# A change to a kernel

A Trainium2 kernel in raw Bass. Each change is traced through the code before it is run; then its result is given, and at the end why.

## The inputs

From the reference program:

~~~python
kernel_name = 'mk_vit_tower_d1_tok_img1024_r4_8afc2c'
~~~

The reference program's inputs, by name, type and shape:

~~~text
x: float32 [64, 3, 96, 96]
L0_tok_ln1_w: float32 [768]
L0_tok_ln1_b: float32 [768]
L0_tok_lin_w: float32 [768, 256]
L0_tok_lin_b: float32 [256]
L0_tok_ln2_w: float32 [256]
L0_tok_ln2_b: float32 [256]
L0_tok_pos_embedding: float32 [1, 37, 256]
L0_tok_cls_token: float32 [1, 1, 256]
L0_attn_Wq: float32 [256, 256]
L0_attn_bq: float32 [256]
L0_attn_Wk: float32 [256, 256]
L0_attn_bk: float32 [256]
L0_attn_Wv: float32 [256, 256]
L0_attn_bv: float32 [256]
L0_attn_Wo: float32 [256, 256]
L0_attn_bo: float32 [256]
L0_ffn_Wg: float32 [256, 1024]
L0_ffn_bg: float32 [1024]
L0_ffn_Wu: float32 [256, 1024]
L0_ffn_bu: float32 [1024]
L0_ffn_Wd: float32 [1024, 256]
L0_ffn_bd: float32 [256]
L0_ffn_Wq: float32 [256, 512]
L0_ffn_keys: float32 [4, 64, 2, 64]
L0_ffn_down_embed: float32 [1024, 256]
L0_ffn_up_embed: float32 [1024, 256]
~~~

## The kernel

This version passes the check below. Parts that the changes do not touch are left out, as marked.

~~~python
from contextlib import ExitStack
import concourse.bass as bass
from concourse import mybir
F32 = mybir.dt.float32
F32R = mybir.dt.float32r
BF16 = mybir.dt.bfloat16
ALU = mybir.AluOpType
ACT = mybir.ActivationFunctionType
AX = mybir.AxisListType.X
B, CH, IMG, P = 64, 3, 96, 16
NP_ = (IMG // P) ** 2
S = NP_ + 1
PD = P * P * CH
D = 256
H, DK = 16, 16
G = 3
R = G * S
C = R + 1
NA = -(-B // G)
KP = PD // 128
KG = 2
KD = D // 128
HC = H // KD
HB = H // 4
QR = 32
NQ = 128 // QR
N = B * S
NB = -(-N // 128)
F = 1024
KF = F // 128
NP = -(-NB // 2)
HM = KF // 2
PW = 2 * 128
PH, NK, RET = 4, 64, 64
NE = 1024
XR = NE // NK
T8 = 8
EPS = 1e-5
NU = 2
BIG = 65536.0
def late(t, n):
    return not isinstance(t, int) or t >= n
def steps(engine, body, n, ahead, behind):
    first = -ahead
    lo = 4
    hi = n - ahead
    hi -= (hi - lo) % 2
    for t in range(first, lo):
        body(t // 2, t % 2, lambda k, t=t: 0 <= t + k < n)
    with engine.Fori(lo // 2, hi // 2) as j:
        for u in (0, 1):
            body(j, u, lambda k: True)
    for t in range(hi, n + behind):
        body(t // 2, t % 2, lambda k, t=t: 0 <= t + k < n)
def tile_at(j, u, k):
    q = u + k
    return 2 * j + q, j + q // 2, q % 2
def vit_tower(nc, I, out, h1_dram):
    with ExitStack() as ctx:
        def sb(name, shape, dt=F32):
            return ctx.enter_context(nc.sbuf_tensor(name, shape, dt))
        def sem(name):
            return ctx.enter_context(nc.semaphore(name))
        ident = sb("ident", [128, 128])
        parity = sb("parity", [128, 2])
        bq = sb("bq", [128, KD])
        bq_even_odd = sb("bq_even_odd", [128, KD, 2])
        bk = sb("bk", [128, KD])
        eps = sb("eps", [128, 1])
        mhalf = sb("mhalf", [128, 1])
        minus_one = sb("minus_one", [128, 1])
        wd_hi = sb("wd_hi", [128, KF, D], F32R)
        wd_lo = sb("wd_lo", [128, KF, D], F32R)
        bg = sb("bg", [128, KF])
        bu = sb("bu", [128, KF])
        simw_hi = sb("simw_hi", [128, KD, 2 * PH * NK], F32R)
        simw_lo = sb("simw_lo", [128, KD, 2 * PH * NK], F32R)
        h1 = sb("h1", [C, 2, D])
        w_lin = sem("w_lin")
        w_a = sem("w_a")
        w_sim = sem("w_sim")
        w_b = sem("w_b")
        w_b2 = sem("w_b2")
        w_b3 = sem("w_b3")
        const_f = sem("const_f")
        const_c = sem("const_c")
        mask_ready = sem("mask_ready")
        mask_moved = sem("mask_moved")
        rows_ps = sem("rows_ps")
        rows_ready = sem("rows_ready")
        spread_ps = sem("spread_ps")
        w_bias = sem("w_bias")
        bias_ready = sem("bias_ready")
        heads_ready = sem("heads_ready")
        fold_ready = sem("fold_ready")
        ones_ready = sem("ones_ready")
        centred = sem("centred")
        first_hi_ready = sem("first_hi_ready")
        first_lo_ready = sem("first_lo_ready")
        lin_hi_ready = sem("lin_hi_ready")
        lin_lo_ready = sem("lin_lo_ready")
        simw_hi_ready = sem("simw_hi_ready")
        pos_ready = sem("pos_ready")
        h1_stored = [sem("h1_stored0"), sem("h1_stored1")]
        h_loaded = [sem("h_loaded0"), sem("h_loaded1"), sem("h_loaded2"), sem("h_loaded3")]
        wide_hi = sem("wide_hi")
        wide_lo = sem("wide_lo")
        simw_ps = sem("simw_ps")
        simw_ready = sem("simw_ready")
        hx = sb("hx", [128, 4, D])
        stf = sb("stf", [128, 4, 6])
        mvf = sb("mvf", [128, 4, 2])
        vef = sb("vef", [128, 1])
        neg_mean = sb("neg_mean", [128, 1])
        rstdf = sb("rstdf", [128, 4])
        shift = sb("shift", [128, 4])
        hf = sb("hf", [128, 2, D])
        hfT_hi = sb("hfT_hi", [128, 2, KD, PW], F32R)
        hfT_lo = sb("hfT_lo", [128, 2, KD, PW], F32R)
        sims = sb("sims", [128, 2, 2, PH, NK])
# ... lines 121 to 125 left out
        with ExitStack() as cp:
            def sp_(name, shape, dt=F32):
                return cp.enter_context(nc.sbuf_tensor(name, shape, dt))
            lin_w = sp_("lin_w", [128, KP, D])
            lin_f = sp_("lin_f", [128, KP, D])
            mask_f = sp_("mask_f", [128, 2 * C + 2 * HB * C])
            wqf = sp_("wqf", [2 * RET, PH, D])
            keys = sp_("keys", [2 * RET, PH, NK])
            ln1_wb = sp_("ln1_wb", [128, KP, QR + 1])
            rows_sb = sp_("rows_sb", [QR + 1, D])
            ones_f = sp_("ones_f", [QR + 1, 128])
            first_hi = sp_("first_hi", [128, KP, D], F32R)
            first_lo = sp_("first_lo", [128, KP, D], F32R)
            colsum = sp_("colsum", [128, D])
            off = sp_("off", [C, D])
# ... lines 141 to 147 left out
        def ps(name, shape):
            return ctx.enter_context(nc.psum_tensor(name, shape, F32))
# ... lines 150 to 164 left out
        def width(p):
            return min(NB - 2 * p, 2) * 128
        def features(ps, p):
            return ps[:, :, :].rearrange("p b (m w) -> p (b m) w", m=2)[:, :, 0:width(p)]
# ... lines 169 to 180 left out
        def experts(pe, c):
            pe.wait_ge(q["lo_ready"], min((c + 1) // 2, NP - 1) + 1)
            if c:
                pe.wait_ge(q["silu_ready"], c)
            by_feature(pe, ps_e, down_hi, down_lo, c).then_inc(q["e_ps"], 1)
# ... lines 186 to 193 left out
        def gates_product(pe, c):
            if c:
                pe.wait_ge(q["gate_ready"], c)
            by_feature(pe, ps_g, wg_hi, wg_lo, c).then_inc(q["gate_ps"], 1)
        def hfT_bank(p):
            return ps_e[:, 0, :] if p else ps_m
        def transpose_pair(pe, p):
# ... lines 201 to 204 left out
            for k in range(KD):
                for t in tiles:
                    col = k * PW + t % 2 * 128
                    i = pe.transpose(hfT_bank(p)[:, col:col + 128], hf[:, t % 2, k * 128:(k + 1) * 128], ident[:, :])
            i.then_inc(q["hfT_ps"], 1)
        def similarities(pe, t):
# ... lines 211 to 221 left out
        def out_bank(t):
            return ps_m if t == NB - 1 else ps_out
        def by_k(ap, w):
            return ap.rearrange("p (k c) -> p k c", k=KD)[:, :, 0:w]
        def round_hfT(act, p):
            w = width(p)
            act.wait_ge(q["hfT_ps"], p + 1)
            if p >= 2:
                act.wait_ge(q["up_ps"], 2 * p - 2)
                act.wait_ge(q["gate_ps"], 2 * p - 2)
                act.wait_ge(q["e_ps"], 2 * p - 2)
                act.wait_ge(q["sim_ps"], 2 * p - 2)
            act.activation(hfT_hi[:, p % 2, :, 0:w], by_k(hfT_bank(p), w), ACT.Copy).then_inc(q["hi_ready"], 1)
        def split_hfT(dve, p):
            w = width(p)
            dve.wait_ge(q["hi_ready"], p + 1)
            dve.tensor_tensor(hfT_lo[:, p % 2, :, 0:w], by_k(hfT_bank(p), w), hfT_hi[:, p % 2, :, 0:w],
                              ALU.subtract).then_inc(q["lo_ready"], 1)
# ... lines 240 to 245 left out
        def stats(dve, t):
            dve.wait_ge(h_loaded[t % 4], 16 * (t // 4 + 1))
            if t >= 4:
                dve.wait_ge(q["mvf_ready"], t - 3)
            dve.bn_stats(stf[:, t % 4, :], hx[:, t % 4, :]).then_inc(q["stf_ready"], 1)
        def aggregate_f(dve, t):
            dve.wait_ge(q["stf_ready"], t + 1)
            if t >= 4:
                dve.wait_ge(q["shift_ready"], t - 3)
            dve.bn_aggr(mvf[:, t % 4, :], stf[:, t % 4, :]).then_inc(q["mvf_ready"], 1)
# ... lines 256 to 270 left out
        def norm_f(act, t):
            act.wait_ge(q["shift_ready"], t + 1)
            if t >= 2:
                act.wait_ge(q["hfT_ps"], t // 2)
            act.activation(hf[:, t % 2, :], hx[:, t % 4, :], ACT.Identity, bias=shift[:, t % 4:t % 4 + 1],
                           scale=rstdf[:, t % 4:t % 4 + 1]).then_inc(q["hf_ready"], 1)
        def top_keys(dve, t):
            dve.wait_ge(q["sims_ready"], t + 1)
            for p in range(2):
                for n in range(PH):
                    i = dve.max(top[:, p, n, :], sims[:, t % 2, p, n, :])
            i.then_inc(q["top_ready"], 1)
# ... lines 283 to 288 left out
        def best_pairs(dve, t):
            dve.wait_ge(q["grid_ready"], t + 1)
            for n in range(PH):
                i = dve.max(best[:, n, :], grid[:, n, :, :].rearrange("p a b -> p (a b)"))
            i.then_inc(q["best_ready"], 1)
        def relative(dve, t):
            dve.wait_ge(q["best_ready"], t + 1)
            dve.tensor_tensor(rel[:, :, :], best[:, :, :],
                              best[:, :, 0:1].to_broadcast([128, PH, T8]),
                              ALU.subtract).then_inc(q["rel_ready"], 1)
        with ExitStack() as ca:
            def sa(name, shape, dt=F32):
                return ca.enter_context(nc.sbuf_tensor(name, shape, dt))
            lin_hi = sa("lin_hi", [128, KP, D], F32R)
            lin_lo = sa("lin_lo", [128, KP, D], F32R)
            lin_bias = sa("lin_bias", [C, D])
            ln2_w = sa("ln2_w", [C, D])
# ... lines 306 to 321 left out
            xin = sa("xin", [C, 2, PD])
            xT = sa("xT", [128, 2, KP, C])
            st1 = sa("st1", [C, 2, 12])
            st2 = sa("st2", [C, 2, 6])
# ... lines 326 to 330 left out
            rstd = sa("rstd", [C, 3, 2])
            xT_hi = sa("xT_hi", [128, KP, C], F32R)
            xT_lo = sa("xT_lo", [128, KP, C], F32R)
            y = sa("y", [C, D])
            neg_mu3 = sa("neg_mu3", [C, 1])
# ... lines 336 to 350 left out
            x_loaded = [ctx.enter_context(nc.semaphore(f"x_loaded{u}")) for u in (0, 1)]
            xT_loaded = [ctx.enter_context(nc.semaphore(f"xT_loaded{u}")) for u in (0, 1)]
# ... lines 353 to 358 left out
            ve_ready = [ctx.enter_context(nc.semaphore(f"ve_ready{k}")) for k in range(3)]
            rstd1_ready = sem("rstd1_ready")
            mr_ready = sem("mr_ready")
            off_ready = sem("off_ready")
            colsum_ready = sem("colsum_ready")
            rstd2_ready = sem("rstd2_ready")
            rstd3_ready = sem("rstd3_ready")
            xT_hi_ready = sem("xT_hi_ready")
            xT_ready = sem("xT_ready")
            lin_ps = sem("lin_ps")
            y_ready = sem("y_ready")
            negmu3_ready = sem("negmu3_ready")
            shift3_ready = sem("shift3_ready")
            yw_ready = sem("yw_ready")
            h_ready = sem("h_ready")
            hb_ready = sem("hb_ready")
            hn_ready = sem("hn_ready")
            hnT_ps = sem("hnT_ps")
            hnT_ready = sem("hnT_ready")
            k_ps = sem("k_ps")
            q_ps = sem("q_ps")
            v_ps = sem("v_ps")
            k_ready = sem("k_ready")
            q_ready = sem("q_ready")
            mask_zero = sem("mask_zero")
            bqe_ready = sem("bqe_ready")
            v_ready = sem("v_ready")
            s_ps = sem("s_ps")
            max_ready = sem("max_ready")
            diag_ready = sem("diag_ready")
            st_ps = sem("st_ps")
            p_ready = sem("p_ready")
            pv_ps = sem("pv_ps")
            rden_ready = sem("rden_ready")
            oT_ready = sem("oT_ready")
            wo_ps = sem("wo_ps")
            h1_ready = sem("h1_ready")
            block = ca.enter_context(nc.Block())
            loads_a = [
                (parity[:, :], I["parity"]), (bk[:, :], I["bk"]), (bq[:, :], I["bq"]), (ident[:, :], I["ident"]),
            ]
            loads_a2 = [
                (wv[:, :, :], I["wv"]), (wk[:, :, :], I["wk"]), (wq[:, :, :], I["wq"]),
                (bv[:, :], I["bv"].to_broadcast([C, D])),
                (nident[:, :], I["nident"]), (bo[:, :], I["bo"].to_broadcast([C, D])), (wo[:, :, :], I["wo"]),
            ]
            loads_mask = [(mask_f[r * QR:r * QR + 4, :], I["mask"]) for r in range(NQ)]
            loads_rows = [(ln2_w[:, :], I["ln2_w"]), (pos_add[:, :], I["ln2_b_cls"]), (pos[:, :], I["pos"])]
            loads_b = [
                (down[:, :, :], I["down"]),
                (wg[:, :, :], I["wg"]), (wu[:, :, :], I["wu"]), (bg[:, :], I["bg"]), (bu[:, :], I["bu"]),
                (wd[:, :, :], I["wd"]),
            ]
            n_loads_lin = 16 * 2
            n_loads_a = 16 * (len(loads_a) + len(loads_a2) + len(loads_mask))
            n_loads_rows = 16 * len(loads_rows)
            @block.sync
            def _(sp):
                def load_x(t, j, u):
                    if late(t, 2):
                        sp.wait_ge(st1_ready, t - 1)
                    sp.dma_start(xin[:, u, :], I["x"][t, :, :]).then_inc(x_loaded[u], 16)
                def load_xT(t, j, u):
                    if late(t, 2):
                        sp.wait_ge(xT_ready, t - 1)
                    sp.dma_start(xT[:, u, :, :], I["xT"][t, :, :, :]).then_inc(xT_loaded[u], 16)
                def store(t, j, u):
                    sp.wait_ge(h1_ready, t + 1)
                    if isinstance(t, int) and t == NA - 1:
                        new = B - (NA - 1) * G
                        sp.dma_start(h1_dram[(B - new) * S:B * S, :],
                                     h1[R - new * S:R, u, :]).then_inc(h1_stored[u], 16)
                    else:
                        sp.dma_start(h1_dram[bass.ds(t * R, R), :], h1[0:R, u, :]).then_inc(h1_stored[u], 16)
                def body(j, u, has):
                    if has(4) and late(tile_at(j, u, 4)[0], 4):
                        load_xT(*tile_at(j, u, 4))
                        load_x(*tile_at(j, u, 4))
                    if has(-1):
                        store(*tile_at(j, u, -1))
                    if has(3) and not has(4):
                        for v in (0, 1):
                            sp.wait_ge(h1_stored[v], 16 * (3 - v))
                        for v in range(4):
                            sp.dma_start(hx[:, v, :], h1_dram[v * 128:(v + 1) * 128, :]).then_inc(h_loaded[v], 16)
                load_xT(0, 0, 0)
                sp.dma_start(lin_w[:, :, :], I["lin_w"]).then_inc(w_lin, 16)
                load_x(0, 0, 0)
                for dst, src in ((wqf[:, :, :], I["wqf"]), (keys[:, :, :], I["keys"])):
                    sp.dma_start(dst, src).then_inc(w_sim, 16)
                load_xT(1, 0, 1)
                for dst, src in loads_rows:
                    sp.dma_start(dst, src).then_inc(w_b, 16)
                load_x(1, 0, 1)
                for dst, src in loads_a2:
                    sp.dma_start(dst, src).then_inc(w_a, 16)
                load_x(2, 1, 0)
                load_xT(2, 1, 0)
                sp.wait_ge(mask_ready, 1)
                for r in range(H // HB):
                    sp.dma_start(diag[C:C + 4, r * HB:(r + 1) * HB, :],
                                 mask_b[0:4, 2 * C + HB * C:2 * C + 2 * HB * C]
                                 .rearrange("p (a b) -> p a b", a=HB)).then_inc(mask_moved, 16)
                sp.wait_ge(const_c, 1)
                sp.dma_start(sum_lhs[C:C + 4, :], mask_b[0:4, C:2 * C]).then_inc(mask_moved, 16)
                load_x(3, 1, 1)
                load_xT(3, 1, 1)
                for dst, src in loads_b:
                    sp.dma_start(dst, src).then_inc(w_b2, 16)
                steps(sp, body, NA, 4, 1)
            @block.gpsimd
            def _(pool):
                pool.memset(mask_f[:, :], 0.0).then_inc(mask_zero, 1)
                pool.memset(ones_f[:, :], 1.0).then_inc(ones_ready, 1)
                pool.memset(sum_lhs[:, :], 1.0).then_inc(const_c, 1)
                pool.memset(eps[:, :], EPS).then_inc(const_f, 1)
                pool.memset(mhalf[:, :], -0.5).then_inc(const_f, 1)
                pool.memset(minus_one[:, :], -1.0).then_inc(const_f, 1)
                pool.wait_ge(const_f, 3)
                def make_rstd(k, t, var, dst, done):
                    if late(t, 1):
                        pool.wait_ge(done, t)
                    pool.tensor_tensor(ve[:, k, :], var, eps[0:C, :], ALU.add).then_inc(ve_ready[k], 1)
                    pool.wait_ge(ve_ready[k], t + 1)
                    pool.tensor_tensor(dst, ve[:, k, :], mhalf[0:C, :], ALU.pow).then_inc(done, 1)
# ... lines 484 to 492 left out
                def rstd_y(t, j, u):
                    pool.wait_ge(mv2_ready, t + 1)
                    if late(t, 2):
                        pool.wait_ge(h_ready, t - 1)
                    make_rstd(1, t, mv2[:, u, 1:2], rstd[:, 1, u:u + 1], rstd2_ready)
# ... lines 498 to 512 left out
                    pool.wait_ge(h_ready, t + 1)
                    if late(t, 2):
                        pool.wait_ge(h1_ready, t - 1)
                    pool.tensor_tensor(hb[:, u, :], h[:, u, :], bo[:, :], ALU.add).then_inc(hb_ready, 1)
                def diagonals(t, b):
                    heads = slice(b * HB, (b + 1) * HB)
                    pool.wait_ge(max_ready, 4 * t + b + 1)
                    pool.tensor_tensor(diag[0:C, heads, :],
                                       nident[:, :].unsqueeze(1).to_broadcast([C, HB, C]),
                                       mx[:, heads].unsqueeze(2).to_broadcast([C, HB, C]),
                                       ALU.mult).then_inc(diag_ready, 1)
                def body(j, u, has):
                    t = tile_at(j, u, 0)[0]
                    if has(0):
                        residual_base(*tile_at(j, u, 0))
                        diagonals(t, 0)
                        diagonals(t, 1)
                    if has(2):
                        rstd_y(*tile_at(j, u, 2))
                    if has(0):
                        diagonals(t, 2)
                        diagonals(t, 3)
                    if has(2):
                        scale_shift_h(*tile_at(j, u, 2))
                    if has(3):
                        rstd_x(*tile_at(j, u, 3))
                    if has(1) and not has(2):
                        for v in range(4):
                            scale_shift_f(pool, v)
                steps(pool, body, NA, 3, 1)
            @block.vector
            def _(dve):
                dve.memset(v_eo[:, :, :, :], 0.0).then_inc(heads_ready, 1)
                dve.memset(ones_eo[:, :, :], 0.0).then_inc(heads_ready, 1)
                dve.wait_ge(heads_ready, 2)
                for e in range(2):
                    dve.memset(ones_eo[:, e, e * DK:(e + 1) * DK], 1.0).then_inc(heads_ready, 1)
                def fold_gain():
                    dve.wait_ge(w_lin, n_loads_lin)
                    for k in range(0, KP, KG):
                        dve.tensor_tensor(lin_f[:, k:k + KG, :], lin_w[:, k:k + KG, :],
                                          ln1_wb[:, k:k + KG, 0:1].to_broadcast([128, KG, D]),
                                          ALU.mult).then_inc(fold_ready, 1)
                def low_linear():
                    for k in range(0, KP, KG):
                        dve.wait_ge(first_hi_ready, k // KG + 1)
                        dve.tensor_tensor(first_lo[:, k:k + KG, :], lin_f[:, k:k + KG, :], first_hi[:, k:k + KG, :],
                                          ALU.subtract).then_inc(first_lo_ready, 1)
                def centre():
                    for k in range(0, KP, KG):
                        dve.wait_ge(first_lo_ready, k // KG + 1)
                        dve.scalar_tensor_tensor(lin_f[:, k:k + KG, :],
                                                 colsum[:, :].unsqueeze(1).to_broadcast([128, KG, D]), -1.0 / PD,
                                                 lin_f[:, k:k + KG, :], ALU.mult, ALU.add).then_inc(centred, 1)
                def low_centred():
                    for k in range(0, KP, KG):
                        dve.wait_ge(lin_hi_ready, k // KG + 1)
                        dve.tensor_tensor(lin_lo[:, k:k + KG, :], lin_f[:, k:k + KG, :], lin_hi[:, k:k + KG, :],
                                          ALU.subtract).then_inc(lin_lo_ready, 1)
                def bf16_masks():
                    dve.wait_ge(w_a, n_loads_a)
                    dve.tensor_tensor(bq_even_odd[:, :, :], bq[:, :].unsqueeze(2).to_broadcast([128, KD, 2]),
                                      parity[:, :].unsqueeze(1).to_broadcast([128, KD, 2]),
                                      ALU.mult).then_inc(bqe_ready, 1)
                    dve.tensor_copy(mask_b[:, :], mask_f[:, :]).then_inc(mask_ready, 1)
                def fold_bias():
                    dve.wait_ge(spread_ps, 1)
                    dve.tensor_copy(colsum[:, :], ps_m[:, 0:D]).then_inc(colsum_ready, 1)
                    dve.wait_ge(w_bias, 16)
                    dve.tensor_tensor(lin_bias[:, :], ps_y[0:C, 0:D], lin_bias[:, :], ALU.add).then_inc(bias_ready, 1)
                    dve.wait_ge(colsum_ready, 1)
                    dve.wait_ge(bias_ready, 1)
                def positions():
                    dve.wait_ge(w_b, n_loads_rows)
                    dve.tensor_tensor(pos_add[:, :], pos_add[:, :], pos[:, :], ALU.add).then_inc(pos_ready, 1)
                    dve.wait_ge(pos_ready, 1)
                def aggregate(ready, mv, st, done, t, u):
                    if isinstance(t, int):
                        dve.wait_ge(ready, t + 1)
                    dve.bn_aggr(mv[:, u, :], st[:, u, :]).then_inc(done, 1)
                def normaliser(t, j, u):
                    dve.wait_ge(pv_ps, t + 1)
                    dve.reciprocal(rden[:, :, :],
                                   ps_o[:, KD * C:2 * KD * C].rearrange("p (k c) -> p k c", k=KD)).then_inc(rden_ready, 1)
                def normalise(t, j, u):
                    dve.wait_ge(rden_ready, t + 1)
                    dve.tensor_tensor(oT[:, :, :], ps_o[:, 0:KD * C].rearrange("p (k c) -> p k c", k=KD),
                                      rden[:, :, :], ALU.mult).then_inc(oT_ready, 1)
# ... lines 601 to 616 left out
                def stats1(t, j, u):
                    dve.wait_ge(x_loaded[u], 16 * (j + 1))
                    dve.bn_stats(st1[:, u, 0:6], xin[:, u, 0:PD // 2])
                    dve.bn_stats(st1[:, u, 6:12], xin[:, u, PD // 2:PD]).then_inc(st1_ready, 1)
# ... lines 621 to 636 left out
                def split_xT(t, j, u):
                    dve.wait_ge(xT_hi_ready, t + 1)
                    if late(t, 1):
                        dve.wait_ge(lin_ps, t)
                    if not isinstance(t, int):
                        dve.wait_ge(st3_ready, t)
                    dve.tensor_tensor(xT_lo[:, :, :], xT[:, u, :, :], xT_hi[:, :, :],
                                      ALU.subtract).then_inc(xT_ready, 1)
                def weigh(t, j, u):
                    if not late(t, 1):
                        positions()
                    dve.wait_ge(mv2_ready, t + 1)
                    dve.scalar_tensor_tensor(yw[:, :], y[:, :], mv2[:, u, 0:1], ln2_w[:, :],
                                             ALU.subtract, ALU.mult).then_inc(yw_ready, 1)
                def tokens(t, j, u):
                    dve.wait_ge(rstd2_ready, t + 1)
                    dve.wait_ge(yw_ready, t + 1)
                    if late(t, 2):
                        dve.wait_ge(hb_ready, t - 1)
                        dve.wait_ge(hn_ready, t - 1)
                    dve.scalar_tensor_tensor(h[:, u, :], yw[:, :], rstd[:, 1, u:u + 1], pos_add[:, :],
                                             ALU.mult, ALU.add).then_inc(h_ready, 1)
                    dve.wait_ge(h_ready, t + 1)
                    dve.bn_stats(st3[:, u, :], h[:, u, :]).then_inc(st3_ready, 1)
                def values(t, j, u):
                    dve.wait_ge(v_ps, t + 1)
                    dve.tensor_tensor(v_eo[:, u, :, :].rearrange("p h (e d) -> p h e d", e=2)[:, :, :, 0:DK],
                                      ps_l[0:C, 0:D].rearrange("p (h e d) -> p h e d", e=2, d=DK),
                                      bv[:, :].rearrange("p (h e d) -> p h e d", e=2, d=DK),
                                      ALU.add).then_inc(v_ready, 1)
                def low_simw():
                    dve.wait_ge(simw_hi_ready, 1)
                    dve.tensor_tensor(simw_lo[:, :, :], simw[:, :, :], simw_hi[:, :, :],
                                      ALU.subtract).then_inc(simw_ready, 1)
                def low_wide(n, lo, w, hi):
                    dve.wait_ge(wide_hi, n + 1)
                    dve.tensor_tensor(lo[:, :, :], w[:, :, :], hi[:, :, :], ALU.subtract).then_inc(wide_lo, 1)
                def body(j, u, has):
                    t2, u2 = tile_at(j, u, 2)[::2]
                    t3, u3 = tile_at(j, u, 3)[::2]
                    if has(2):
                        embed(*tile_at(j, u, 2))
                    if has(0):
                        row_max(*tile_at(j, u, 0), 0, 1)
                    if has(2):
                        aggregate(st2_ready, mv2, st2, mv2_ready, t2, u2)
                    if has(2) and not has(1):
                        split_xT(*tile_at(j, u, 3))
                    if has(0):
                        row_max(*tile_at(j, u, 0), 1, 4)
                    if has(0) and not has(1):
                        split_hfT(dve, 0)
                    if has(-1):
                        normaliser(*tile_at(j, u, -1))
                        normalise(*tile_at(j, u, -1))
                    if has(2):
                        weigh(*tile_at(j, u, 2))
                        tokens(*tile_at(j, u, 2))
                    if has(2) and not has(1):
                        bf16_masks()
                    if has(3) and (has(1) or not has(2)):
                        split_xT(*tile_at(j, u, 3))
                    if has(3) and not has(2):
                        low_linear()
                    if has(2):
                        aggregate(st3_ready, mv3, st3, mv3_ready, t2, u2)
                    if has(1):
                        values(*tile_at(j, u, 1))
                    if has(1) and not has(0):
                        low_centred()
                    if has(3):
                        stats1(*tile_at(j, u, 3))
                    if has(-1):
                        residual(*tile_at(j, u, -1))
                    if has(2) and not has(3):
                        for v in range(4):
                            stats(dve, v)
                        for v in range(4):
                            aggregate_f(dve, v)
                        low_wide(0, down_lo, down, down_hi)
                    if has(1) and not has(2):
                        low_simw()
                        low_wide(1, wu_lo, wu, wu_hi)
                    if has(0) and not has(1):
                        low_wide(2, wg_lo, wg, wg_hi)
                    if has(-1) and not has(0):
                        low_wide(3, wd_lo, wd, wd_hi)
                    if has(3):
                        aggregate(st1_ready, mv1, st1, mv1_ready, t3, u3)
                    if has(3) and not has(2):
                        fold_bias()
                    if has(2) and not has(1):
                        centre()
                fold_gain()
                steps(dve, body, NA, 3, 1)
            @block.scalar
            def _(act):
                def norm3(t, j, u):
                    act.wait_ge(shift3_ready, t + 1)
                    act.activation(hn[:, :], h[:, u, :], ACT.Identity, bias=shift3[:, u:u + 1],
                                   scale=rstd[:, 2, u:u + 1]).then_inc(hn_ready, 1)
                def round_xT(t, j, u):
                    act.wait_ge(xT_loaded[u], 16 * (j + 1))
                    if late(t, 1):
                        act.wait_ge(lin_ps, t)
                    act.activation(xT_hi[:, :, :], xT[:, u, :, :], ACT.Copy).then_inc(xT_hi_ready, 1)
                def round_weights():
                    for k in range(0, KP, KG):
                        act.wait_ge(fold_ready, k // KG + 1)
                        act.activation(first_hi[:, k:k + KG, :], lin_f[:, k:k + KG, :],
                                       ACT.Copy).then_inc(first_hi_ready, 1)
                def round_centred():
                    for k in range(0, KP, KG):
                        act.wait_ge(centred, k // KG + 1)
                        act.activation(lin_hi[:, k:k + KG, :], lin_f[:, k:k + KG, :],
                                       ACT.Copy).then_inc(lin_hi_ready, 1)
                def copy_rows():
                    act.wait_ge(rows_ps, 1)
                    act.activation(rows_sb[:, :], ps_o[0:QR + 1, 0:D], ACT.Copy).then_inc(rows_ready, 1)
                def round_wide(hi, w):
                    act.wait_ge(w_b2, 16 * len(loads_b))
                    act.activation(hi[:, :, :], w[:, :, :], ACT.Copy).then_inc(wide_hi, 1)
                def round_simw():
                    act.wait_ge(simw_ps, 1)
                    src = ps_s[:, :, 0:PH * NK].rearrange("p (e k) c -> p k e c", e=2)
                    act.activation(simw[:, :, :].rearrange("p k (e c) -> p k e c", e=2), src, ACT.Copy)
                    act.activation(simw_hi[:, :, :].rearrange("p k (e c) -> p k e c", e=2), src,
                                   ACT.Copy).then_inc(simw_hi_ready, 1)
                def copy_hnT(t, j, u):
                    act.wait_ge(hnT_ps, t + 1)
                    act.activation(hnT[:, :, :], ps_y[:, 0:KD * C].rearrange("p (k c) -> p k c", k=KD),
                                   ACT.Copy).then_inc(hnT_ready, 1)
                def copy_k(t, j, u):
                    if not late(t, 1):
                        act.wait_ge(w_a, n_loads_a)
                        act.wait_ge(bqe_ready, 1)
                    act.wait_ge(k_ps, t + 1)
                    for c in range(KD):
                        i = act.activation(kT[:, c, :], ps_x[:, c * C:(c + 1) * C], ACT.Identity,
                                           bias=bk[:, c:c + 1])
                    i.then_inc(k_ready, 1)
                def exp_scores(t, j, u):
                    for b in range(4):
                        act.wait_ge(st_ps, 4 * t + b + 1)
                        i = act.activation(pT[:, b * HB:(b + 1) * HB, :],
                                           ps_s[0:C, b, 0:HB * C].rearrange("p (h q) -> p h q", h=HB),
                                           ACT.Exp, scale=float(DK) ** -0.5)
                    i.then_inc(p_ready, 1)
                def copy_q(t, j, u):
                    act.wait_ge(q_ps, t + 1)
                    for c in range(KD):
                        for e in range(2):
                            i = act.activation(q_eo[:, c, e, :], ps_y[:, c * C:(c + 1) * C], ACT.Identity,
                                               bias=bq_even_odd[:, c, e:e + 1], scale=parity[:, e:e + 1])
                    i.then_inc(q_ready, 1)
                def body(j, u, has):
                    if has(1):
                        norm3(*tile_at(j, u, 1))
                    if has(3):
                        round_xT(*tile_at(j, u, 3))
                        if not late(tile_at(j, u, 3)[0], 1):
                            round_weights()
                            copy_rows()
                        if has(2) and not has(1):
                            round_simw()
                            round_centred()
                    if has(1):
                        copy_hnT(*tile_at(j, u, 1))
                        copy_k(*tile_at(j, u, 1))
                    if has(0) and not has(1):
                        round_hfT(act, 0)
                    if has(0):
                        exp_scores(*tile_at(j, u, 0))
                    if has(1):
                        copy_q(*tile_at(j, u, 1))
                    if has(0) and not has(1):
                        round_wide(wd_hi, wd)
                    if has(3) and not has(4):
                        round_wide(down_hi, down)
                    if has(2) and not has(3):
                        round_wide(wu_hi, wu)
                    if has(1) and not has(2):
                        round_wide(wg_hi, wg)
                        norm_f(act, 0)
                        norm_f(act, 1)
                act.dma_start(ln1_wb[:, :, :], I["ln1_wb"]).then_inc(w_lin, 16)
                act.dma_start(lin_bias[:, :], I["lin_b"].to_broadcast([C, D])).then_inc(w_bias, 16)
                for dst, src in loads_a:
                    act.dma_start(dst, src).then_inc(w_a, 16)
                act.wait_ge(mask_zero, 1)
                for dst, src in loads_mask:
                    act.dma_start(dst, src).then_inc(w_a, 16)
                steps(act, body, NA, 3, 1)
                copy_sims(act, 0)
            @block.tensor
            def _(pe):
                def row_products():
                    pe.wait_ge(w_lin, n_loads_lin)
                    for k in range(KP):
                        i = pe.matmul(ps_o[0:QR + 1, 0:D], ln1_wb[:, k, :], lin_w[:, k, :],
                                      start=k == 0, stop=k == KP - 1)
                    i.then_inc(rows_ps, 1)
                def spread_rows():
                    pe.wait_ge(rows_ready, 1)
                    pe.wait_ge(ones_ready, 1)
                    pe.matmul(ps_m[:, 0:D], ones_f[0:1, :], rows_sb[0:1, :], start=True, stop=True)
                    pe.matmul(ps_y[0:C, 0:D], ones_f[QR:QR + 1, 0:C], rows_sb[QR:QR + 1, :],
                              start=True, stop=True).then_inc(spread_ps, 1)
                def scores_for_max(t, j, u):
                    if not late(t, 1):
                        pe.wait_ge(mask_ready, 1)
                        pe.wait_ge(simw_hi_ready, 1)
                    pe.wait_ge(k_ready, t + 1)
                    pe.wait_ge(q_ready, t + 1)
                    if late(t, 1):
                        pe.wait_ge(p_ready, t)
                    for c in range(KD):
                        for e in range(2):
                            for r in range(NQ):
                                s = 2 * c + e
                                pe.matmul(ps_s[0:C, r, s * C:(s + 1) * C], q_eo[r * QR:(r + 1) * QR, c, e, :],
                                          kT[r * QR:(r + 1) * QR, c, :], start=s == 0, stop=False)
                    for r in range(NQ):
                        pe.matmul(ps_s[0:C, r, 0:HB * C], mask_b[r * QR:r * QR + 4, 0:C],
                                  mask_b[r * QR:r * QR + 4, 2 * C:2 * C + HB * C],
                                  start=False, stop=True).then_inc(s_ps, 1)
                def project_o(t, j, u):
                    pe.wait_ge(oT_ready, t + 1)
                    for k in range(KD):
                        i = pe.matmul(ps_o[0:C, 0:D], oT[:, k, :], wo[:, k, :], start=k == 0, stop=k == KD - 1)
                    i.then_inc(wo_ps, 1)
                def scores(t, j, u):
                    for c in range(KD):
                        for r in range(NQ):
                            if c == 0:
                                pe.wait_ge(max_ready, 4 * t + r + 1)
                            pe.matmul(ps_s[0:C, r, 2 * c * C:2 * (c + 1) * C], kT[r * QR:(r + 1) * QR, c, :],
                                      q_eo[r * QR:(r + 1) * QR, c, :, :], start=c == 0, stop=False)
                def transpose_hn(t, j, u):
                    pe.wait_ge(hn_ready, t + 1)
                    if late(t, 1):
                        pe.wait_ge(q_ready, t)
                    for k in range(KD):
                        i = pe.transpose(ps_y[:, k * C:(k + 1) * C], hn[:, k * 128:(k + 1) * 128], ident[0:C, 0:C])
                    i.then_inc(hnT_ps, 1)
                def shift(t, j, u):
                    if not late(t, 1):
                        pe.wait_ge(mask_moved, 16 * (H // HB + 1))
                    for b in range(4):
                        pe.wait_ge(diag_ready, 4 * t + b + 1)
                        pe.matmul(ps_s[0:C, b, 0:HB * C], sum_lhs[:, :], diag[:, b * HB:(b + 1) * HB, :],
                                  start=False, stop=True).then_inc(st_ps, 1)
                def project_v(t, j, u, late_y):
                    pe.wait_ge(hnT_ready, t + 1)
                    if not late(t, 1):
                        pe.wait_ge(w_a, n_loads_a)
                    pe.wait_ge(y_ready, late_y)
                    for k in range(KD):
                        i = pe.matmul(ps_l[0:C, 0:D], hnT[:, k, :], wv[:, k, :], start=k == 0, stop=k == KD - 1)
                    i.then_inc(v_ps, 1)
                def project_k(t, j, u):
                    for m in range(KD):
                        for k in range(KD):
                            i = pe.matmul(ps_x[:, m * C:(m + 1) * C], wk[:, k, m * 128:(m + 1) * 128], hnT[:, k, :],
                                          start=k == 0, stop=k == KD - 1)
                    i.then_inc(k_ps, 1)
                def project_q(t, j, u):
                    for m in range(KD):
                        for k in range(KD):
                            i = pe.matmul(ps_y[:, m * C:(m + 1) * C], wq[:, k, m * 128:(m + 1) * 128], hnT[:, k, :],
                                          start=k == 0, stop=k == KD - 1)
                    i.then_inc(q_ps, 1)
                def fold_similarities():
                    pe.wait_ge(w_sim, 32)
                    for k in range(KD):
                        for n in range(PH):
                            for e in range(2):
                                half = slice(e * RET, (e + 1) * RET)
# ... lines 915 to 918 left out
                def linear(t, j, u):
# ... lines 920 to 924 left out
                    w_hi, w_lo = (lin_hi, lin_lo) if late(t, NU) else (first_hi, first_lo)
                    for k in range(KP):
                        if not late(t, 1) and k % KG == 0:
                            pe.wait_ge(first_lo_ready, k // KG + 1)
                        elif late(t, NU) and not late(t, NU + 1) and k % KG == 0:
                            pe.wait_ge(lin_lo_ready, k // KG + 1)
                        if not late(t, 1) and k == KG:
                            spread_rows()
                        pe.matmul(ps_l[0:C, 0:D], xT_hi[:, k, :], w_lo[:, k, :], start=k == 0, stop=False)
                        pe.matmul(ps_l[0:C, 0:D], xT_hi[:, k, :], w_hi[:, k, :], start=False, stop=False)
                        i = pe.matmul(ps_l[0:C, 0:D], xT_lo[:, k, :], w_hi[:, k, :], start=False, stop=k == KP - 1)
                    i.then_inc(lin_ps, 1)
                def weighted_values(t, j, u):
# ... lines 938 to 999 left out
        with ExitStack() as cb:
            def sbb(name, shape, dt=F32):
                return cb.enter_context(nc.sbuf_tensor(name, shape, dt))
# ... lines 1003 to 1020 left out
            stored = [cb.enter_context(nc.semaphore(f"stored{u}")) for u in (0, 1)]
            hr_loaded = [cb.enter_context(nc.semaphore(f"hr_loaded{u}")) for u in (0, 1)]
            block = cb.enter_context(nc.Block())
            def rows_at(t):
                return N - 128 if t == NB - 1 else t * 128
            @block.sync
            def _(sp):
                def load_h(t):
                    sp.wait_ge(q["hf_ready"], t - 3)
                    sp.dma_start(hx[:, t % 4, :], h1_dram[rows_at(t):rows_at(t) + 128, :]).then_inc(h_loaded[t % 4], 16)
                def load_residual(t):
                    if t >= 2:
                        sp.wait_ge(stored[t % 2], 16 * (t // 2))
                    sp.dma_start(hr[:, t % 2, :],
                                 h1_dram[rows_at(t):rows_at(t) + 128, :]).then_inc(hr_loaded[t % 2], 16)
                def store(t):
                    sp.wait_ge(q["res_ready"], t + 1)
                    new = N - (NB - 1) * 128 if t == NB - 1 else 128
                    sp.dma_start(out[rows_at(t) + 128 - new:rows_at(t) + 128, :],
                                 hr[128 - new:128, t % 2, :]).then_inc(stored[t % 2], 16)
                sp.dma_start(bd[:, :], I["bd"].to_broadcast([128, D])).then_inc(w_b3, 16)
                sp.dma_start(up[:, :, :], I["up"]).then_inc(w_b3, 16)
                for u in (0, 1):
                    sp.wait_ge(h1_stored[u], 16 * ((NA + 1 - u) // 2))
                for t in range(-3, NB + 1):
                    if t + 7 < NB:
                        load_h(t + 7)
                    if t >= 1:
                        store(t - 1)
                    if 0 <= t + 1 < NB:
                        load_residual(t + 1)
                for u in (0, 1):
                    sp.wait_ge(stored[u], 16 * ((NB + 1 - u) // 2))
            @block.gpsimd
            def _(pool):
                pool.memset(heads_one[:, :], float(PH)).then_inc(q["const_ready"], 1)
                pool.wait_ge(w_b3, 32)
                def add_heads(t, half, done):
                    n = 2 * half + 1
                    if half == 0:
                        pool.wait_ge(q["picked_ready"], PH * t + n + 1)
                    else:
                        pool.wait_ge(q["rest_ready"], t + 1)
                    pool.dma_start(coef[:, t % 2, half, :], pair[:, n, :, :].rearrange("p a b -> p (a b)"),
                                   accum_op=ALU.add).then_inc(done, 16)
                def residual_base(t):
                    pool.wait_ge(hr_loaded[t % 2], 16 * (t // 2 + 1))
                    pool.tensor_tensor(hr[:, t % 2, :], hr[:, t % 2, :], bd[:, :], ALU.add).then_inc(q["hxb_ready"], 1)
                def add_halves(t):
                    pool.wait_ge(q["low_done"], 16 * (t + 1))
                    pool.wait_ge(q["high_done"], 16 * (t + 1))
                    pool.dma_start(coef[:, t % 2, 0, :], coef[:, t % 2, 1, :],
                                   accum_op=ALU.add).then_inc(q["full_done"], 16)
                for t in range(-1, NB):
                    if 0 <= t < NB - 1:
                        add_heads(t, 0, q["low_done"])
                        add_heads(t, 1, q["high_done"])
                    if t + 5 < NB:
                        scale_shift_f(pool, t + 5)
                    if t >= 0:
                        residual_base(t)
                    if 0 <= t < NB - 1:
                        add_halves(t)
# ... lines 1084 to 1099 left out
                def head_sums(t):
                    dve.wait_ge(q["erel_ready"], t + 1)
                    dve.tensor_reduce(zsum[:, :], erel[:, :, :], AX, ALU.add).then_inc(q["z_ready"], 1)
                def log_sum_exp(t):
                    dve.wait_ge(q["log_ready"], t + 1)
                    dve.scalar_tensor_tensor(neg_lse[:, :], log_z[:, :], -1.0, best[:, :, 0],
                                             ALU.mult, ALU.subtract).then_inc(q["lse_ready"], 1)
# ... lines 1107 to 1217 left out
                def exp_best(t):
                    act.wait_ge(q["rel_ready"], t + 1)
                    act.activation(erel[:, :, :], rel[:, :, :], ACT.Exp).then_inc(q["erel_ready"], 1)
# ... lines 1221 to 1228 left out
                def log_sums(t):
                    act.wait_ge(q["z_ready"], t + 1)
                    act.activation(log_z[:, :], zsum[:, :], ACT.Ln).then_inc(q["log_ready"], 1)
# ... lines 1232 to 1272 left out
            def _(pe):
# ... lines 1274 to 1286 left out
                def transpose_coef(t):
# ... lines 1288 to 1296 left out
                    for n, src in enumerate(sources):
# ... lines 1298 to 1301 left out
                        for m in range(NE // 128):
                            i = pe.matmul(ps_u[:, m // 4, (m % 4) * 128:(m % 4 + 1) * 128],
                                          src[:, m * 128:(m + 1) * 128], ident[:, :],
                                          start=n == 0 and m % 4 == 0, stop=n == len(sources) - 1 and m % 4 == 3,
                                          is_transpose=True)
# ... lines 1307 to 1334 left out
def kernel(**inputs):
# ... lines 1336 to 1339 left out
    def rows(w):
        return np.ascontiguousarray(w.reshape(-1, 128, w.shape[1]).transpose(1, 0, 2))
    def cols(b):
        return np.ascontiguousarray(b.reshape(-1, 128).T)
    def image_rows(w):
        r = np.zeros((C, D), np.float32)
        for g in range(G):
            r[g * S:(g + 1) * S] = w
        return r
    def token_rows(first, other):
        return image_rows(np.concatenate([first[None], np.tile(other, (NP_, 1))]))
    def halves(w):
        return np.ascontiguousarray(w.reshape(RET, 2, PH, -1).transpose(1, 0, 2, 3).reshape(2 * RET, PH, -1))
    ln1_wb = np.zeros((128, KP, QR + 1), np.float32)
    ln1_wb[:, :, 0] = cols(a["tok_ln1_w"])
    ln1_wb[:, :, QR] = cols(a["tok_ln1_b"])
    n = IMG // P
    patches = a["x"].reshape(B, CH, n, P, n, P).transpose(0, 2, 4, 3, 5, 1).reshape(B, NP_, PD)
    x = np.zeros((NA, C, PD), np.float32)
    for t in range(NA):
        for g in range(G):
            x[t, g * S + 1:(g + 1) * S] = patches[min(G * t, B - G) + g]
    xT = x.reshape(NA, C, KP, 128).transpose(0, 3, 2, 1)
    image = np.zeros((G, C), np.float32)
    for g in range(G):
# ... lines 1365 to 1369 left out
    mask = np.concatenate([
        np.concatenate([ones, image_q]), np.concatenate([ones, image]),
        np.tile(np.concatenate([far, near_k]), (1, HB)), np.tile(np.concatenate([far, near_q]), (1, HB)),
    ], axis=1)
    feeds = {
        "x": x, "xT": xT,
        "ident": np.eye(128, dtype=np.float32),
        "nident": -np.eye(C, dtype=np.float32),
        "parity": np.tile(np.kron(np.eye(2, dtype=np.float32), np.ones((DK, 1), np.float32)), (NQ, 1)),
        "mask": mask,
        "ln1_wb": ln1_wb,
        "lin_w": rows(a["tok_lin_w"]), "lin_b": a["tok_lin_b"][None],
        "ln2_w": token_rows(np.zeros(D, np.float32), a["tok_ln2_w"]),
        "ln2_b_cls": token_rows(a["tok_cls_token"][0, 0], a["tok_ln2_b"]),
        "pos": image_rows(a["tok_pos_embedding"][0]),
        "wq": rows(a["attn_Wq"].T), "wk": rows(a["attn_Wk"].T), "wv": rows(a["attn_Wv"].T),
        "wo": rows(a["attn_Wo"].T),
        "bq": cols(a["attn_bq"]), "bk": cols(a["attn_bk"]),
        "bv": a["attn_bv"][None], "bo": a["attn_bo"][None],
        "wg": rows(a["ffn_Wg"]), "wu": rows(a["ffn_Wu"]), "wd": rows(a["ffn_Wd"]),
# ... lines 1390 to 1396 left out
    args = {k[3:]: nc.dram_tensor(k, v.shape, F32, kind="ExternalInput").ap() for k, v in feeds.items()}
    out = nc.dram_tensor("out", (N, D), F32, kind="ExternalOutput").ap()
    h1_dram = nc.dram_tensor("h1_dram", (N, D), F32, kind="Internal").ap()
# ... lines 1400 to 1403 left out
~~~

## The check

Each version is built for the chip and then run in the instruction-level simulator with its race detector on. The run must end, and the outputs must be finite and agree with the reference within bounds. A version can fail by a data race, a semaphore race, a deadlock, NaN or inf, wrong values, a read of memory that it has not written, or a refusal by the build. The simulator fills memory that was never written with NaN and refuses most reads of bytes that still belong to an earlier tile.

## Change 1, to the kernel above

~~~diff
--- before.py
+++ after.py
@@ -76,9 +76,11 @@
         simw_hi = sb("simw_hi", [128, KD, 2 * PH * NK], F32R)
         simw_lo = sb("simw_lo", [128, KD, 2 * PH * NK], F32R)
         h1 = sb("h1", [C, 2, D])
-        w_lin = sem("w_lin")
+        w_gain = sem("w_gain")
+        w_lin = [sem(f"w_lin{k}") for k in range(KP // KG)]
         w_a = sem("w_a")
         w_sim = sem("w_sim")
+        w_ident = sem("w_ident")
         w_b = sem("w_b")
         w_b2 = sem("w_b2")
         w_b3 = sem("w_b3")
@@ -395,7 +397,7 @@
             h1_ready = sem("h1_ready")
             block = ca.enter_context(nc.Block())
             loads_a = [
-                (parity[:, :], I["parity"]), (bk[:, :], I["bk"]), (bq[:, :], I["bq"]), (ident[:, :], I["ident"]),
+                (parity[:, :], I["parity"]), (bk[:, :], I["bk"]), (bq[:, :], I["bq"]),
             ]
             loads_a2 = [
                 (wv[:, :, :], I["wv"]), (wk[:, :, :], I["wk"]), (wq[:, :, :], I["wq"]),
@@ -409,7 +411,6 @@
                 (wg[:, :, :], I["wg"]), (wu[:, :, :], I["wu"]), (bg[:, :], I["bg"]), (bu[:, :], I["bu"]),
                 (wd[:, :, :], I["wd"]),
             ]
-            n_loads_lin = 16 * 2
             n_loads_a = 16 * (len(loads_a) + len(loads_a2) + len(loads_mask))
             n_loads_rows = 16 * len(loads_rows)
             @block.sync
@@ -442,7 +443,8 @@
                         for v in range(4):
                             sp.dma_start(hx[:, v, :], h1_dram[v * 128:(v + 1) * 128, :]).then_inc(h_loaded[v], 16)
                 load_xT(0, 0, 0)
-                sp.dma_start(lin_w[:, :, :], I["lin_w"]).then_inc(w_lin, 16)
+                for k in range(0, KP, KG):
+                    sp.dma_start(lin_w[:, k:k + KG, :], I["lin_w"][:, k:k + KG, :]).then_inc(w_lin[k // KG], 16)
                 load_x(0, 0, 0)
                 for dst, src in ((wqf[:, :, :], I["wqf"]), (keys[:, :, :], I["keys"])):
                     sp.dma_start(dst, src).then_inc(w_sim, 16)
@@ -548,8 +550,9 @@
                 for e in range(2):
                     dve.memset(ones_eo[:, e, e * DK:(e + 1) * DK], 1.0).then_inc(heads_ready, 1)
                 def fold_gain():
-                    dve.wait_ge(w_lin, n_loads_lin)
+                    dve.wait_ge(w_gain, 16)
                     for k in range(0, KP, KG):
+                        dve.wait_ge(w_lin[k // KG], 16)
                         dve.tensor_tensor(lin_f[:, k:k + KG, :], lin_w[:, k:k + KG, :],
                                           ln1_wb[:, k:k + KG, 0:1].to_broadcast([128, KG, D]),
                                           ALU.mult).then_inc(fold_ready, 1)
@@ -692,8 +695,6 @@
                     if has(2):
                         weigh(*tile_at(j, u, 2))
                         tokens(*tile_at(j, u, 2))
-                    if has(2) and not has(1):
-                        bf16_masks()
                     if has(3) and (has(1) or not has(2)):
                         split_xT(*tile_at(j, u, 3))
                     if has(3) and not has(2):
@@ -726,6 +727,7 @@
                     if has(3) and not has(2):
                         fold_bias()
                     if has(2) and not has(1):
+                        bf16_masks()
                         centre()
                 fold_gain()
                 steps(dve, body, NA, 3, 1)
@@ -799,9 +801,11 @@
                             copy_rows()
                         if has(2) and not has(1):
                             round_simw()
-                            round_centred()
                     if has(1):
                         copy_hnT(*tile_at(j, u, 1))
+                    if has(1) and not has(0):
+                        round_centred()
+                    if has(1):
                         copy_k(*tile_at(j, u, 1))
                     if has(0) and not has(1):
                         round_hfT(act, 0)
@@ -819,10 +823,11 @@
                         round_wide(wg_hi, wg)
                         norm_f(act, 0)
                         norm_f(act, 1)
-                act.dma_start(ln1_wb[:, :, :], I["ln1_wb"]).then_inc(w_lin, 16)
+                act.dma_start(ln1_wb[:, :, :], I["ln1_wb"]).then_inc(w_gain, 16)
                 act.dma_start(lin_bias[:, :], I["lin_b"].to_broadcast([C, D])).then_inc(w_bias, 16)
                 for dst, src in loads_a:
                     act.dma_start(dst, src).then_inc(w_a, 16)
+                act.dma_start(ident[:, :], I["ident"]).then_inc(w_ident, 16)
                 act.wait_ge(mask_zero, 1)
                 for dst, src in loads_mask:
                     act.dma_start(dst, src).then_inc(w_a, 16)
@@ -831,8 +836,10 @@
             @block.tensor
             def _(pe):
                 def row_products():
-                    pe.wait_ge(w_lin, n_loads_lin)
+                    pe.wait_ge(w_gain, 16)
                     for k in range(KP):
+                        if k % KG == 0:
+                            pe.wait_ge(w_lin[k // KG], 16)
                         i = pe.matmul(ps_o[0:QR + 1, 0:D], ln1_wb[:, k, :], lin_w[:, k, :],
                                       start=k == 0, stop=k == KP - 1)
                     i.then_inc(rows_ps, 1)
@@ -873,6 +880,8 @@
                             pe.matmul(ps_s[0:C, r, 2 * c * C:2 * (c + 1) * C], kT[r * QR:(r + 1) * QR, c, :],
                                       q_eo[r * QR:(r + 1) * QR, c, :, :], start=c == 0, stop=False)
                 def transpose_hn(t, j, u):
+                    if not late(t, 1):
+                        pe.wait_ge(w_ident, 16)
                     pe.wait_ge(hn_ready, t + 1)
                     if late(t, 1):
                         pe.wait_ge(q_ready, t)
~~~

### Trace

1. Hunks in the diff's order.
- Semaphores: `w_lin` becomes a list of KP // KG = 3, and `w_gain` and `w_ident` are new.
- `loads_a` loses `ident`, going from 4 entries to 3.
- `n_loads_lin` is removed.
- SP: the `lin_w` load becomes three DMAs of [128, 2, 256], one semaphore each.
- `fold_gain` (DVE): waits `w_gain`, then `w_lin[k // KG]` per slice.
- DVE body: `bf16_masks()` moves from after `tokens` to just before `centre()`.
- ACT body: `round_centred()` moves from the has(2)-not-has(1) trip to the has(1)-not-has(0) trip, between `copy_hnT` and `copy_k`.
- ACT start: `ln1_wb` signals `w_gain`, and `ident` signals `w_ident`.
- `row_products` (PE): per-slice waits.
- `transpose_hn` (PE): waits `w_ident` for tile 0.

2. Numbers. S = 37, R = 111, C = 112, NA = 22, PD = 768, KP = 6, KD = 2. `steps(..., 3, 1)` starts at t = -3. "has(2) and not has(1)" holds only at t = -2. "has(1) and not has(0)" holds only at t = -1, since has(1) is already false at t = 21. Inside the Fori every `has` is true, so neither moved block repeats.

3. Does every part of `lin_w` have a wait before its read? Slices start at k = 0, 2, 4 and use indices 0, 1, 2. Each DMA adds 16 to its own semaphore, and each reader waits for 16. The Trainium skill's DMA page says only the full 16 means that all data landed, and asks for one semaphore per transfer in flight; this layout gives that. DVE multiplies `lin_w[:, k:k + KG, :]` after `w_lin[k // KG]`. PE waits at k = 0, 2, 4 before reading k and k + 1. `ln1_wb` has `w_gain` at 16 on both engines. Both old users of `n_loads_lin` are rewritten. The source slice and the destination slice have equal shapes.

4. Does the `w_a` total still match? It was 16 * (4 + 7 + 4) = 240 and is now 16 * (3 + 7 + 4) = 224. Increments are 3 on ACT, 7 on SP and 4 masks on ACT, so 14 * 16 = 224. All printed waits use `n_loads_a`, the final total, so no partial count can satisfy one.

5. Who reads `ident` first? The printed readers are all on PE: `transpose_hn`, `transpose_pair` and `transpose_coef`. `transpose_hn` at t = 0 now waits `w_ident` for 16 before its first transpose; the other two belong to the feed-forward and follow on PE. The DMA is issued by ACT with no wait ahead of it.

6. Moving `bf16_masks` removes an implied order. In the old code, DVE passed its `w_a` wait before `aggregate(st3_ready, ...)` for tile 0. So `mv3_ready`, then `shift3_ready`, `hn_ready` and `hnT_ready` all came after every `w_a` load. Now that aggregate runs first, and `round_centred()`, whose `centred` wait also came after the `w_a` wait, is moved behind `copy_hnT(0)`, so `hnT_ready` = 1 no longer implies every `w_a` load. Readers of those loads must be checked one by one.
- `ident` in `transpose_hn`: the new wait covers it.
- `wv`: `project_v` has `pe.wait_ge(w_a, n_loads_a)` for tile 0.
- `wk`, `wq`: `project_k` and `project_q` have no wait of their own, and PE's `body` is left out. Neither waits `hnT_ready` either, though both read `hnT`; the printed wait for it is `project_v`'s. In the passing code they therefore need to stand behind `project_v(0)` on PE, and that also puts them behind its `w_a` wait.
- `bk`, `bq_even_odd`, `parity`: `copy_k` waits `w_a` and `bqe_ready`, and `copy_q` follows on ACT.
- `bv`: `values(0)` is at DVE t = -1, after `bf16_masks`.
- `bo`: `residual_base(0)` is at pool t = 0. Pool's `rstd_y(1)` at t = -1 has already waited `mv2_ready` >= 2, which DVE gives only at t = -1, after `bf16_masks`.
- `nident`: `diagonals` waits `max_ready`, downstream of scores that wait `mask_ready`.
- `wo`: `project_o` comes after these on PE.

7. Can the later `mask_ready` stall anything? SP waits `mask_ready` after issuing `load_x(2)` and `load_xT(2)`. Those need `st1_ready` 1 and `xT_ready` 1, both given by DVE at t = -3. DVE up to the new place needs x(1) and xT(1), issued earlier, and `loads_a2` is issued before `load_x(2)`. Nothing that DVE needs lies behind SP's `mask_ready` wait. `loads_b` and x(3) follow it, so they are only ordered later than before. Memory that they might reuse gains order from this move.

8. Does moving `round_centred` make a cycle? It waits `centred` 1..3, which DVE gives at the end of t = -2. ACT at t = -1 now runs `norm3(0)`, `round_xT(2)`, `copy_hnT(0)`, `round_centred`, `copy_k(0)`. `norm3(0)` needs `shift3_ready`, fed by the t = -2 aggregate. `round_xT(2)` needs xT(2) and `lin_ps` 2, whose `xT_ready` 2 is DVE's `split_xT(1)` at t = -2. `copy_hnT(0)` needs `transpose_hn(0)`.
   DVE at t = -1 runs `embed(1)` through `split_xT(2)`, which needs `xT_hi_ready` 3, then `values(0)`, then `low_centred`. `values(0)` needs `v_ps`, whose `project_v(0)` needs `hnT_ready`, and ACT supplies that before `round_centred`. `low_centred` then finds `lin_hi_ready`. If PE put `linear(2)` before `project_v(0)`, the old code would already block, because `low_centred` followed `values(0)` there too. `copy_k` after `round_centred` adds no edge backwards. No cycle arises in the printed lines.

9. Did the old `centred` wait on ACT protect `norm3(0)`, `round_xT(2)` or `copy_hnT(0)`? `norm3(0)` has `shift3_ready`. `round_xT(2)` overwrites `xT_hi` after `lin_ps` 2, and `linear(1)` needs `xT_ready` 2, so `split_xT(1)` has finished too. `copy_hnT` reads `ps_y`, which `fold_bias` read at DVE t = -3, before the values behind `hn` exist. Each is covered without `centred`.

10. Is `lin_f` intact for the later read? `centre` writes each slice before its `centred` increment. `low_centred`, already at t = -1, reads `lin_f` after `lin_hi_ready`, so the last reader of `lin_f` is unchanged. `linear` at t = 0 and 1 uses `first_hi` and `first_lo`; t = 2 waits `lin_lo_ready` per slice, which implies `lin_hi_ready`.

11. Four more semaphores are allocated. The full count cannot be formed because parts of `q` and other lists are left out, and SBUF is unchanged.

12. Weighing. The riskiest access is PE's read of `wk` and `wq` at tile 0, whose implied cover was lost; `pe.wait_ge(w_a, n_loads_a)` in `project_v`, which the `hnT` dependence places first, closes it. `ident` is closed by its new wait. What remains is doubt over the unprinted PE body. The forecast is a pass.

Verdict before the run: it passes the check (chance of passing: 86 in 100).

### Result

The version passed the check. It also gave the right result on a Trainium2 chip.

## Why change 1 passed

A near version failed with a data race:

~~~text
RaceCondition: Single-core race (core 0)
READ(ident) without proper synchronization with prior op WRITE(ident) that updates w_a to 64, but this READ only waited on w_a >= 0. The prior op is SDMA packets on HWDGE queue of Activation (qActDynamicHW) engines 0,1,2,3,4,5,6,7,8,9,10,11,12,13,14,15 (#5 on engine 0).
Prior Instruction I-1172 : ACT DMACopy out=[dt.float32@ident_set:[[128, 128], [1, 128]]] in=[dt.float32@in_ident_set:[[128, 128], [1, 128]]] queue=qActDynamicHW mode=Copy oob_is_err=True cce_op=AluOpType.bypass single_packet=False ant_dge_precooked=True  update:S[w_a]+=16
[cut]
~~~

From that version to this one:

~~~diff
--- before.py
+++ after.py
@@ -81,4 +81,5 @@
         w_a = sem("w_a")
         w_sim = sem("w_sim")
+        w_ident = sem("w_ident")
         w_b = sem("w_b")
         w_b2 = sem("w_b2")
@@ -397,5 +398,5 @@
             block = ca.enter_context(nc.Block())
             loads_a = [
-                (parity[:, :], I["parity"]), (bk[:, :], I["bk"]), (bq[:, :], I["bq"]), (ident[:, :], I["ident"]),
+                (parity[:, :], I["parity"]), (bk[:, :], I["bk"]), (bq[:, :], I["bq"]),
             ]
             loads_a2 = [
@@ -827,4 +828,5 @@
                 for dst, src in loads_a:
                     act.dma_start(dst, src).then_inc(w_a, 16)
+                act.dma_start(ident[:, :], I["ident"]).then_inc(w_ident, 16)
                 act.wait_ge(mask_zero, 1)
                 for dst, src in loads_mask:
@@ -879,4 +881,6 @@
                                       q_eo[r * QR:(r + 1) * QR, c, :, :], start=c == 0, stop=False)
                 def transpose_hn(t, j, u):
+                    if not late(t, 1):
+                        pe.wait_ge(w_ident, 16)
                     pe.wait_ge(hn_ready, t + 1)
                     if late(t, 1):
~~~

The easiest place to break was PE's first read of `ident`, in `transpose_hn` for tile 0. In the kernel before the change no wait there named the load of `ident`. The cover was indirect: `bf16_masks()` ran `dve.wait_ge(w_a, n_loads_a)` before DVE's `aggregate(st3_ready, ...)` for tile 0, and the `hn_ready` that PE waits for comes downstream of that aggregate; it also came after ACT's `round_centred()`, whose `centred` wait follows that `w_a` wait.

The change moves `bf16_masks()` to just before `centre()`, behind that aggregate. It also moves `round_centred()` behind `norm3(0)` on ACT, and with both moves `hn_ready` at 1 says nothing about `w_a`. The version holds because `ident` gets its own semaphore, and `pe.wait_ge(w_ident, 16)` stands ahead of the first transpose.

The near version lacks exactly those lines: `ident` is still in `loads_a` and signals `w_a`. Its message names the pair, the ACT DMA writing `ident` that "updates w_a to 64" and a READ that "only waited on w_a >= 0". The reading instruction is cut off; that it is the transpose in `transpose_hn` is likely, since the added wait stands there.

That the read needs a wait on its load comes from the message; that only the full increment of 16 shows all the data landed comes from the Trainium skill's DMA page. Of the other loads on `w_a`, `wv` keeps its printed wait in `project_v`, and `bk` and `parity` keep theirs in `copy_k`. DVE's own reads stand behind the wait in `bf16_masks`, and the reads of `bo`, `nident` and `wo` are covered through signals that DVE gives after it. `project_k` and `project_q` rest on PE's left-out body.

The trace in hindsight. The forecast was right. Step 6 decided it: it saw that `hnT_ready` no longer implies the `w_a` loads, and closed `ident` with the new wait. Step 9's phrase "which `fold_bias` read at DVE t = -3, before the values behind `hn` exist" is true but leaves its ground unsaid: DVE's program order puts `fold_bias` before the t = -2 aggregate that leads to `hn`. Its claim that `linear(1)` needs `xT_ready` 2 rests on left-out lines of `linear`. Steps 5, 6 and 8 rest on PE's left-out body, for `ident`'s later readers, for `wk` and `wq` behind `project_v`, and for the order of `linear(2)`. The simulator pass settles those doubts, and the semaphore count, for this check; the chip gave the right result separately.

To carry over. When a block that holds a wait is moved later on one engine, list the other engines' reads that were covered only through that wait, and check that each still stands, before its first read, behind a wait on the load's full count, either on its own engine or through signals given after such a wait.
